# TensorE issue order for the next layer's first projections during the last hop of layers 0 and 1

A Trainium2 kernel in raw Bass, reviewed for correctness before it was run.

## The reference

~~~python
import numpy as np
import jax
import jax.numpy as jnp
def _softmax(x, axis=-1):
    return jax.nn.softmax(x, axis=axis)
def _gelu(x):
    return jax.nn.gelu(x, approximate=True)
def _silu(x):
    return jax.nn.silu(x)
def _sigmoid(x):
    return jax.nn.sigmoid(x)
def _layernorm(x, axis=-1, eps=1e-05):
    m = jnp.mean(x, axis=axis, keepdims=True)
    v = jnp.var(x, axis=axis, keepdims=True)
    return (x - m) / jnp.sqrt(v + eps)
def _scatter_add(tgt, idx, src, axis=0):
    return tgt.at[idx].add(src)
def _segment_sum(src, seg, n):
    return jax.ops.segment_sum(src, seg, n)
kernel_name = 'mk_gnn_resnorm_d1_gnn_r32_c59dbb'
def setup_inputs(seed: int=0):
    np.random.seed(seed)
    _w = jnp.asarray
    def _rec_inputs():
        import jax
        import jax.numpy as jnp
        _gk = jax.random.key(seed)
        x = -0.0003713 + 1 * jax.random.normal(jax.random.fold_in(_gk, 1), (3125, 256), jnp.float32)
        src = jax.random.randint(jax.random.fold_in(_gk, 2), (50000,), 0, 3125, jnp.int32)
        dst = jax.random.randint(jax.random.fold_in(_gk, 3), (50000,), 0, 3125, jnp.int32)
        _o = jnp.argsort(dst, stable=True)
        src = src[_o]
        dst = dst[_o]
        edge_type_8 = jax.random.randint(jax.random.fold_in(_gk, 12), (50000,), 0, 8, jnp.int32)
        return (x, src, dst, edge_type_8)
    x, src, dst, edge_type_8 = _rec_inputs()
    def _L0_gnn_setup():
        import jax, jax.numpy as jnp
        import numpy as np
        N, E = (50000, 25000)
        IN = HID = OUT = 256
        K = 3
        def _gcn_norm(edge_index, num_nodes):
            row, col = (edge_index[0], edge_index[1])
            deg = jax.ops.segment_sum(jnp.ones((edge_index.shape[1],), jnp.float32), col, num_segments=num_nodes)
            dis = jnp.where(deg > 0, jax.lax.rsqrt(jnp.maximum(deg, 1.0)), 0.0)
            return dis[row] * dis[col]
        def _tagconv(x, src, dst, norm, W, b):
            out = x @ W[0]
            h = x
            for k in range(1, K + 1):
                msg = norm[:, None] * h[src]
                h = jax.ops.segment_sum(msg, dst, num_segments=x.shape[0])
                out = out + h @ W[k]
            return out + b
        key = jax.random.key(seed)
        ks = jax.random.split(key, 9)
        s = 0.02
        return {'x': jax.random.normal(ks[0], (N, IN), dtype=jnp.float32), 'edge_index': jax.random.randint(ks[1], (2, E), 0, N, dtype=jnp.int32), 'edge_type': jax.random.randint(ks[2], (E,), 0, 8, dtype=jnp.int32), 'W1': jax.random.normal(ks[3], (K + 1, IN, HID), dtype=jnp.float32) * s, 'b1': jnp.zeros((HID,), dtype=jnp.float32), 'W2': jax.random.normal(ks[4], (K + 1, HID, HID), dtype=jnp.float32) * s, 'b2': jnp.zeros((HID,), dtype=jnp.float32), 'W3': jax.random.normal(ks[5], (K + 1, HID, OUT), dtype=jnp.float32) * s, 'b3': jnp.zeros((OUT,), dtype=jnp.float32)}
    _L0_gnn_all = _L0_gnn_setup()
    _L0_gnn_in = {k: v for k, v in _L0_gnn_all.items() if k in ('W1', 'b1', 'W2', 'b2', 'W3', 'b3')}
    del _L0_gnn_all
    return {'x': x, 'src': src, 'dst': dst, 'edge_type_8': edge_type_8, 'L0_gnn_W1': _L0_gnn_in['W1'], 'L0_gnn_b1': _L0_gnn_in['b1'], 'L0_gnn_W2': _L0_gnn_in['W2'], 'L0_gnn_b2': _L0_gnn_in['b2'], 'L0_gnn_W3': _L0_gnn_in['W3'], 'L0_gnn_b3': _L0_gnn_in['b3']}
def reference(x, src, dst, edge_type_8, L0_gnn_W1, L0_gnn_b1, L0_gnn_W2, L0_gnn_b2, L0_gnn_W3, L0_gnn_b3):
    import jax
    import jax.numpy as jnp
    def _L0_gnn_ref(x, edge_index, edge_type, W1, b1, W2, b2, W3, b3):
        import jax, jax.numpy as jnp
        import numpy as np
        N, E = (50000, 25000)
        IN = HID = OUT = 256
        K = 3
        def _gcn_norm(edge_index, num_nodes):
            row, col = (edge_index[0], edge_index[1])
            deg = jax.ops.segment_sum(jnp.ones((edge_index.shape[1],), jnp.float32), col, num_segments=num_nodes)
            dis = jnp.where(deg > 0, jax.lax.rsqrt(jnp.maximum(deg, 1.0)), 0.0)
            return dis[row] * dis[col]
        def _tagconv(x, src, dst, norm, W, b):
            out = x @ W[0]
            h = x
            for k in range(1, K + 1):
                msg = norm[:, None] * h[src]
                h = jax.ops.segment_sum(msg, dst, num_segments=x.shape[0])
                out = out + h @ W[k]
            return out + b
        src, dst = (edge_index[0], edge_index[1])
        norm = _gcn_norm(edge_index, x.shape[0])
        h = jax.nn.relu(_tagconv(x, src, dst, norm, W1, b1))
        h = jax.nn.relu(_tagconv(h, src, dst, norm, W2, b2))
        return _tagconv(h, src, dst, norm, W3, b3)
    edge_index = jnp.stack([src, dst])
    x = _layernorm(x + _L0_gnn_ref(x, edge_index, edge_type_8, L0_gnn_W1, L0_gnn_b1, L0_gnn_W2, L0_gnn_b2, L0_gnn_W3, L0_gnn_b3), axis=-1)
    return x
_drawn_inputs = setup_inputs
def setup_inputs(seed=0):
    import zlib
    import numpy as np
    out = dict(_drawn_inputs(seed))
    spreads = {'L0_gnn_b1': (0.0, 0.544), 'L0_gnn_b2': (0.0, 0.1), 'L0_gnn_b3': (0.0, 0.1)}
    factors = {'L0_gnn_W1': 3.608}
    for name, (base, spread) in spreads.items():
        noise = np.random.default_rng([zlib.crc32(name.encode()), seed]).standard_normal(out[name].shape)
        drawn = base * np.exp(spread * noise) if base else spread * noise
        out[name] = jnp.asarray(drawn.astype(out[name].dtype))
    for name, factor in factors.items():
        out[name] = (out[name] * factor).astype(out[name].dtype)
    return out
~~~

## The kernel before

This version passed the check below.

Parts that the change does not touch are left out, as marked.

~~~python
from contextlib import ExitStack
import concourse.bass as bass
from concourse import mybir
P = 128
N = 3125
E = 50000
F = 256
NT = 25
NP = NT * P
TAIL = N - (NT - 1) * P
EVEN = TAIL // 16 * 16
WIN = 128
GRAN = 16
GD = 5
GS = 4
GW = GS * GD
TD = 19
ND = TD * P
DENSE = [*range(TD), NT - 1]
TAILAT = (NT - 1) * P
BH = GS * -(-ND // GW)
BT = TAILAT // GD
NTB = -(-N // GD) - BT
NW = BH + NTB
NG = -(-NW // GS)
NC = BH * GD
TC = TAILAT - BT * GD
NQ = 3
QW = 5
QK = -(-BH // P)
HALF = 64
GH = 32
GV = 5
PG = 2
PW = PG * GV
PF = PW - 1
NPAIR = -(-(N - ND) // (PG * GH))
NE = NPAIR * PW
NR = NE + NTB
NHOP = 2 * (NT - 1 - TD)
NGA = NHOP * PF
NST = GV * (NT - TD)
LONG = ((0, 2), (0, 0), (1, 0))
WG = WIN // GRAN
FULL = (GV - 1) * WG
NSLOT, NFIRST = 24, 16
SGW = 18
FIRST = {3: 2, 5: 5, 6: 7, 8: 10, 9: 15, 11: 17, 12: 20, 14: 22, 15: 25, 16: 27, 18: 30}
STEPS = {2: 2, 4: 5, 6: 7, 8: 10, 10: 13, 12: 15, 14: 18, 16: 20, 18: 23, 19: 25}
JZ = 1536
HP = 125
HN = N // HP
HV = HN + 1
KQ = 2
QB = 2 * QW + 1
MID = (GD - 1) / 2
VALID = MID * MID + 0.5
KEYS = NT * GD
BV = 8
NB = -(-NW // BV)
NO = 3
CST = 22
SPREAD = 17
RULED = 24
OUTSIDE = 4096.0
LONGER = {2: 5, 4: 8, 5: 10, 7: 13, 8: 15, 10: 18, 12: 20, 14: 23, 15: 25, 17: 28, 18: 30}
LAST = {2: 2, 4: 5, 6: 7, 8: 10, 10: 13, 12: 15, 14: 18, 16: 20, 17: 22, 18: 25}
LAG = 3
TAILED = {14: 5, 15: 10, 16: 15, 17: 20}
LATER = (0, 2, 5, 9, 10, 15)
AHEAD = 9
BEHIND_P = {6: (4, 5), 7: (6,)}
KEYED = {("V", 0, 3, 5): 0, ("V", 0, 3, 15): 1}
BEHIND_V = {3: (0, 1), 5: (2, 3), 6: (4, 5), 7: (6,), 19: (7,), 21: (8,), 23: (9,), 24: (10,)}
SECOND = 11
MARKS = {("V", 0, 3, 1): 3, ("V", 0, 3, 3): 5, ("V", 0, 3, 5): 7, ("V", 0, 3, 9): 9, ("V", 0, 3, 18): 11, ("V", 0, 3, 22): 13}
SPLITS = {("V", 0, 3, 8): 3, ("V", 0, 3, 11): 4, ("V", 0, 3, 14): 5}
PAIRED = (6, 6, 2, 2)
MID_D, MID_G, LEAD = 8, 14, 16
NW1 = 6
AQ = (0, 1, 2)
VL = 2
RB = 4
SC = 64.0
SV = 16.0
EPS = 1e-5
XC = (0, 4, 8, 12, 17, 21, 25)
SX = 64.0
SW = 1024.0
NCH = -(-E // P)
PT = 9
LOW = 2.0 ** -5
HIGH = 60000.0
AMAX = 87.5
NAM = 4 * NT
ALU = mybir.AluOpType
ACT = mybir.ActivationFunctionType
AX = mybir.AxisListType
F32 = mybir.dt.float32
F16 = mybir.dt.float16
F8 = mybir.dt.float8e4
I32 = mybir.dt.int32
U8 = mybir.dt.uint8
def rows(t):
    return P if t < NT - 1 else TAIL
def dense(L, k):
    return DENSE[:TD] if (L, k) in LONG else DENSE
def sequence(L, k):
    most, last = [*range(NST - GV)], [*range(NST - GV, NST)]
    if (L, k) == (0, 2):
        return most[:2 * GV] + last + most[2 * GV:]
    return last + most if (L, k) in LONG else most
def schedule():
    out = [("P", 0, 3, t) for t in range(NT)]
    for L in range(3):
        for k in (2, 1, 0):
            done, at, turned, fresh = [], 0, 0, []
            steps = FIRST if (L, k) == (0, 2) else LONGER if (L, k) in LONG else LAST if (L, k) == (2, 0) else STEPS
            for i, t in enumerate(dense(L, k)):
                if L == 0:
                    if i + 1 < TD:
                        out.append(("S", 0, k, dense(L, k)[i + 1]))
                    elif i + 1 == len(dense(L, k)) and k > 0:
                        out.append(("S", 0, k - 1, DENSE[0]))
                    out += [("S", 0, k, tile_of(st)) for st in sequence(L, k)[at:steps.get(i, at)] if st % GV == 0]
                    if i == min(TAILED) - 1 and (L, k) not in LONG:
                        out.append(("S", 0, k, NT - 1))
                out.append(("P", L, k, t))
                if k == 0 and L < 2:
                    out += [("P", L + 1, 3, c) for c in fresh]
                    fresh = done[turned:]
                    out += [("T", L + 1, c) for c in fresh]
                    turned = len(done)
                done.append(t)
                for s in sequence(L, k)[at:steps.get(i, at)]:
                    out.append(("G", L, k, s))
                    if last_step(s):
                        out.append(("P", L, k, tile_of(s)))
                        done.append(tile_of(s))
                at = steps.get(i, at)
        if L < 2:
            out += [("P", L + 1, 3, c) for c in fresh]
            out += [(*what, c) for what in (("T", L + 1), ("P", L + 1, 3)) for c in done[turned:]]
    return out
def by_queue(L, t):
    return L > 0 and t not in (TD - 1, NT - 2)
def tile_of(s):
    return TD + s // GV
def last_step(s):
    return s % GV == GV - 1
def window(g, v):
    return g * GV + (v if g % PG == 0 else (v + 1) % GV)
def fetches(s):
    v, g = s % GV, P // GH * (s // GV)
    q = P // GH if tile_of(s) < NT - 1 else PG
    d = PF * (g // PG) + q * v
    if v < GV - 1:
        return [(d + j, window(g + j, v)) for j in range(q)]
    return [(d + j, window(g + PG * j, v)) for j in range(q // PG)]
def multiplied(s):
    v, g = s % GV, P // GH * (s // GV)
    q = P // GH if tile_of(s) < NT - 1 else PG
    share = PG if last_step(s) else 1
    d = PF * (g // PG) + q * v
    return [(d + j // share, window(g + j, v)) for j in range(q)]
def fetched(L, k):
    hops = [(a, b) for a in range(3) for b in (2, 1, 0)]
    before = hops[:hops.index((L, k))]
    return NGA * len(before) + PF * sum(hop in LONG for hop in before)
def ring(sched):
    slots, use, before = list(range(NFIRST)), {}, {}
    out = {}
    for L, k, s in (it[1:] for it in sched if it[0] == "G"):
        if (L, k) == (0, 1) and len(slots) == NFIRST:
            slots = list(range(NFIRST, NSLOT)) + slots
        for d, _ in fetches(s):
            b = slots.pop(0)
            slots.append(b)
            use[b] = use.get(b, 0) + 1
            out[fetched(L, k) + d] = (b, use[b], before.get(b))
            before[b] = (L, k, s)
    return out
def general_path(nc, x, edges, Ws, bb, vd, out, A8, bank, cst, dg, w, g, lnb, identf, onesf, S, s_msg):
# ... lines 184 to 203 left out
    def op(name, fn, inc=1):
        line.append((name, fn, inc))
    def loop(fns, lp):
        line.append(("loop", fns, lp))
    def opened(e):
        e.sem_inc(S["s_ld"], 1)
# ... lines 210 to 221 left out
    DG = bank[7]
    op("pe", lambda e: e.matmul(DG[:, 0:NT], oh[:, 0:P], oh[:, 0:NT], start=True, stop=False, skip_group_check=True))
    loops = [0]
    def deg_dve(e, i, n0):
# ... lines 226 to 229 left out
    def deg_pe(e, i, n0):
        e.wait_ge(S["s_lp"], i + n0 + 1)
        e.matmul(DG[:, 0:NT], oh[:, 0:P], oh[:, P:P + NT], start=False, stop=False,
                 skip_group_check=True).then_inc(S["s_ld"], 1)
    loop({"dve": deg_dve, "pe": deg_pe}, 0)
# ... lines 235 to 253 left out
    def project(L, k, t, acc, first):
        for c in range(2):
            op("pe", lambda e, c=c: e.matmul(acc, gTs[:, c, t * P:(t + 1) * P], Wf[:, c, k, :],
                                             start=(first and c == 0), stop=False, skip_group_check=True))
    def v_out(t, acc, b):
        op("dve", lambda e: e.tensor_scalar(wt, acc, cst[:, 0, t:t + 1], None, ALU.mult))
# ... lines 260 to 265 left out
    for L in range(3):
# ... lines 267 to 273 left out
        for k in (2, 1, 0):
            for q in range(NQ):
# ... lines 276 to 293 left out
                def hop_pe(e, i, n0, ms=s_msg[loops[0] - 1], tiles=tiles, accs=accs):
                    e.wait_ge(S["s_lp"], 2 * i + n0 + n0 - NCH + 2)
                    e.wait_ge(ms, i * 16 + 16)
                    for n, t in enumerate(tiles):
                        mm = e.matmul(accs[t], oh[:, n * P:(n + 1) * P], msg, start=False, stop=False,
                                      skip_group_check=True)
                    mm.then_inc(S["s_ld"], 1)
# ... lines 301 to 361 left out
def groups_of(i):
    last = [-1] + [(P * (j + 1) - 1) // GW for j in range(TD)] + [NG - 1]
    return list(range(last[i] + 1, last[i + 1] + 1)) if i < len(DENSE) else []
def trailing(sched, empty, split):
# ... lines 366 to 371 left out
    for it in sched:
        if it[0] == "G":
            continue
        if it[0] == "S":
            starts.append(it)
            continue
        if it[0] == "T":
            out.append(it)
            continue
        L, k, t = it[1:]
        if k == 2 and held:
            out.append(held)
            held = None
        if (L, k) == (0, 2):
            if t in dense(L, k):
                gs = [("B", gi) for gi in groups_of(DENSE.index(t) + 1)]
                for n, begun in enumerate(starts):
# ... lines 389 to 392 left out
                waiting = []
            waiting.append(it)
            continue
        if waiting:
# ... lines 397 to 399 left out
        starts = []
        out.append(it)
        if held:
            out.append(held)
        held = ("V",) + it[1:] if k > 0 else None
        if held and (L, k) != (0, 3):
            out.append(held)
            held = None
    return out
def bass_tag_gnn_layernorm(nc, x, xt, table, heads, edges, Ws, bs, vd, vh, out):
    SCHED = schedule()
# ... lines 411 to 414 left out
    for it in SCHED:
        if it[0] == "T":
            turn_no[it[1:]] = len(turn_no)
            numbers = x_no if by_queue(*it[1:]) else t_no
            numbers[it[1:]] = len(numbers)
        elif it[0] == "S":
            s_no[it[1:]] = len(s_no)
        elif it[0] == "G":
            if not last_step(it[3]):
                steps += 1
# ... lines 425 to 431 left out
    RING = ring(SCHED)
    HOPS = [(L, k) for L in range(3) for k in (2, 1, 0)]
# ... lines 434 to 439 left out
    with ExitStack() as ctx:
        def sb(name, shape, dt):
            return ctx.enter_context(nc.sbuf_tensor(name, shape, dt))
        def ps(name, shape, dt):
            return ctx.enter_context(nc.psum_tensor(name, shape, dt))
        def sem(name):
            return ctx.enter_context(nc.semaphore(name))
        A8 = sb("A8", [P, NT, NC], F8)
        AT = sb("AT", [P, NT, TC + HALF], F16)
        V = [sb(f"V{i}", [P, NT, 512], F16) for i in range(2)]
        SG = sb("SG", [P, NE, GH], F8)
        KS = sb("KS", [P, NR], I32)
        KD = sb("KD", [P, NR], F16)
# ... lines 453 to 457 left out
        GB = sb("GB", [P, NSLOT, 512], F16)
# ... lines 459 to 488 left out
        OB = w1[:, 0:NO * P * BV].rearrange("p (r u j v) -> p r u j v", r=NO, u=BV // VL, v=VL)
        iotaB = w1[:, 3072:3072 + P * VL].rearrange("p (j v) -> p j v", v=VL)
        KKb = w1[:, 3328:3328 + QK * P]
        OK = g2[:, 0:NO * KEYS * BV].rearrange("p (r u j v) -> p r u j v", r=NO, u=BV // VL, v=VL)
# ... lines 493 to 497 left out
        OH = v0[0:HP, 6400:6400 + HV * HALF].rearrange("p (u j v) -> p u j v", u=U2, v=VL)
        OQ = v0[0:HP, 8192:8192 + HV * QB].rearrange("p (u j v) -> p u j v", u=U2, v=VL)
        OG = v0[0:HP, 8704:8704 + HV * 4 * NPAIR].rearrange("p (u j v) -> p u j v", u=U2, v=VL)
# ... lines 501 to 508 left out
        G = g1[:, 8960:8960 + 4 * P * (QW + 1)].bitcast(I32).rearrange("p (q s e) -> p q s e", q=QW + 1, s=2)
# ... lines 510 to 517 left out
        for e, (L, k, t) in p_of.items():
            few = (L, k) == (0, 2) or (L, k) == (0, 3) and not 10 <= t < 17
            if (L, k) == (0, 3) and t < len(PAIRED):
                b = PAIRED[t]
            elif (L, k, t) == (0, 2, 0) or k < 3 and t not in dense(L, k):
                b = 7
            elif k < 3 and t == NT - 1:
                b = 6
                free.append(free.pop(free.index(b)))
            else:
                b = next(i for i in free if (not few or i < 5) and (i < 6 or k == 3 or (L, k) in LONG))
                free.remove(b)
                free.append(b)
            bank_of[e] = b
            before = [f for f in range(e) if bank_of[f] == b]
# ... lines 533 to 535 left out
        PB = [bank[bank_of[e]] for e in range(len(p_of))]
# ... lines 537 to 542 left out
        TB = bank[3:5]
        CB = bank[3]
        BB = bank[5:7]
# ... lines 546 to 549 left out
        S = {n: sem(n) for n in names}
# ... lines 551 to 814 left out
        def _(act):
# ... lines 816 to 860 left out
            def columns(gi):
# ... lines 862 to 865 left out
                act.activation(to.rearrange("p a (g w) -> p a g w", w=GD),
                               BB[gi % 2][:, 0:n * KEYS].rearrange("p (g a w) -> p a g w", a=NT, w=GD),
                               ACT.Copy, saturate=False).then_inc(S["s_ev"], 1)
            def last_rows(i):
                act.wait_ge(S["s_ev"], groups_of(i)[-1] + 1)
                if i == TD:
                    act.wait_ge(S["s_at0"], 1)
                    act.activation(AT[HALF:P, NT - 1, :], AT[0:HALF, NT - 1, :], ACT.Copy,
                                   scale=1.0 / SC).then_inc(S["s_at"], 1)
                    return
                act.activation(A8[HALF:P, NT - 1, i * P:(i + 1) * P], A8[0:HALF, NT - 1, i * P:(i + 1) * P], ACT.Copy,
                               scale=1.0 / SC, saturate=False).then_inc(S["s_at"], 1)
            def scaled(ms):
                act.wait_ge(S["s_nr"], turn(ms[0]) + 1)
# ... lines 880 to 884 left out
            for it in trailing(SCHED, 0, 2):
# ... lines 886 to 964 left out
                if k > 0:
                    sc = cst[0:r, 0, t:t + 1]
                elif L < 2:
                    sc = 1.0 / SV
                else:
# ... lines 970 to 990 left out
        def _(pe):
# ... lines 992 to 996 left out
            def build(gi):
# ... lines 998 to 1003 left out
                for k in range(min(GS, NW - gi * GS)):
                    vis = GS * gi + k
                    b = vis // BV
                    if k == 0 or vis % BV == 0:
                        pe.wait_ge(S["s_ob"], 2 * b + 2)
                    mm = pe.matmul(BB[gi % 2][:, k * KEYS:(k + 1) * KEYS], OB[:, b % NO, vis % BV // VL, :, vis % VL],
# ... lines 1010 to 1054 left out
            def selected():
                pe.wait_ge(S["s_rl"], 16)
                pe.wait_ge(S["s_dg"], 2)
                pe.matmul(bank[7][0:NR, 0:8], ruled, identf[0:8, 0:8], start=True, stop=False, skip_group_check=True)
                pe.wait_ge(S["s_pc"], RULED)
                pe.wait_ge(S["s_cp5"], 1)
                for j in range(4):
                    mm = pe.matmul(bank[7][0:NR, 4 + j:5 + j], mine[:, j, :], found[:, :], start=False, stop=(j == 3),
                                   skip_group_check=True)
                mm.then_inc(S["s_gc"], 1)
# ... lines 1065 to 1086 left out
            def tail(L, k, acc):
                t, at = NT - 1, (NT - 1) * P
                hi, lo = acc[0:HALF, 0:F], acc[HALF:P, 0:F]
                for c in range(2):
                    pe.matmul(hi, gT[:, t, c, 0, 0:HALF], Whl[:, L % 2, c, k, 0:F], start=(c == 0),
                              stop=(k == 3 and c == 1), skip_group_check=True)
                    pe.matmul(lo, gT[:, t, c, 0, 0:HALF], Whl[:, L % 2, c, k, F:512], start=(c == 0), stop=False,
                              skip_group_check=True)
                for c in range(2):
                    mm = pe.matmul(lo, gT[:, t, c, 1, 0:HALF], Whl[:, L % 2, c, k, 0:F], start=False,
                                   stop=(k == 3 and c == 1), skip_group_check=True)
                return mm
            def project(L, k, t, acc):
                for c in range(2):
                    pe.matmul(acc[:, :], gT[:, t, c, 0, :], Whl[:, L % 2, c, k, :], start=(c == 0), stop=False,
                              skip_group_check=True)
                    mm = pe.matmul(acc[:, F:512], gT[:, t, c, 1, :], Whl[:, L % 2, c, k, 0:F], start=False,
                                   stop=(k == 3 and c == 1), skip_group_check=True)
                return mm
            def started(k, t):
# ... lines 1107 to 1116 left out
                for c in range(2):
                    pe.matmul(high, gT[:, t, c, 0, 0:r], Whl[:, 0, c, k, low], start=(c == 0), stop=False,
                              skip_group_check=True)
                    if t == NT - 1:
                        pe.matmul(acc[HALF:P, 0:F], gT[:, t, c, 0, 0:r], Whl[:, 0, c, k, F:512], start=(c == 0),
                                  stop=False, skip_group_check=True)
                for c in range(2):
                    mm = pe.matmul(acc[0:r, 0:F], gT[:, t, c, 1, 0:r], Whl[:, 0, c, k, 0:F], start=False, stop=False,
                                   skip_group_check=True)
                mm.then_inc(S["s_pj"], 1)
            def gather(L, k, st):
# ... lines 1128 to 1130 left out
                if st % GV == 0 and L == 0:
                    pe.wait_ge(S["s_pm"], s_no[(L, k, t)] + 1)
                elif st % GV == 0:
                    emptied(p_of[user[e]])
                    if t == NT - 1:
# ... lines 1136 to 1138 left out
                for j, (d, p) in enumerate(multiplied(st)):
# ... lines 1140 to 1143 left out
                    if t == NT - 1:
                        for m in range(2):
                            at = HALF * m + GH * j
                            mm = pe.matmul(acc[at:at + GH, 0:F], SG[:, p, :], GB[:, slot, F * m:F * (m + 1)],
                                           start=False, stop=last_step(st), skip_group_check=True)
                        continue
                    mm = pe.matmul(acc[GH * j:GH * j + GH, :], SG[:, p, :], GB[:, slot, :], start=False,
                                   stop=last_step(st), skip_group_check=True)
                mm.then_inc(S["s_ps" if last_step(st) else "s_gm"], 1)
            def tail_blocks(L, k, first, last):
# ... lines 1154 to 1163 left out
                for a in range(first, last):
                    pe.matmul(acc[0:HALF, 0:F], AT[:, a, TC:TC + HALF], src[:, a, 0:F], start=False, stop=False,
                              skip_group_check=True)
                    pe.matmul(acc[HALF:P, 0:F], AT[:, a, TC:TC + HALF], src[:, a, F:512], start=False,
                              stop=(a == NT - 2), skip_group_check=True)
            def work(it, within={}):
                if it[0] == "G":
                    gather(*it[1:])
                    return
                if it[0] == "S":
                    started(*it[2:])
                    return
                if it[0] == "T":
                    _, L, t = it
                    if by_queue(L, t):
                        return
                    j = t_no[(L, t)]
                    pe.wait_ge(S["s_g"], j + 1)
                    if j >= 2:
                        pe.wait_ge(S["s_tl"], j - 1)
                    elif j == 1:
                        pe.wait_ge(S["s_s5"], 2)
                    else:
                        pe.wait_ge(S["s_kb"], QK // KQ)
                    for c in range(2):
                        at = 2 + j % 2
                        mm = pe.transpose(TB[j % 2][:, c * P:(c + 1) * P], g[:, at, c * P:(c + 1) * P],
                                          identf[:, :])
                    mm.then_inc(S["s_tp"], 1)
                    return
                _, L, k, t = it
                e = pe_no[(L, k, t)]
                if k < 3 and t not in dense(L, k):
                    reckon(L, k, t)
                    return
                if (L, k) == (0, 3):
                    first_projection(t)
                    if t == 15:
                        swapped(1)
                    if t == NT - 2:
                        turned()
                    return
                if L == 0 and (k == 3 or t < NT - 1):
                    pe.wait_ge(S["s_pm"], s_no[(L, k, t)] + 1)
                elif e in user and (k == 3 or t < NT - 1):
                    emptied(p_of[user[e]])
                if (L, k, t) == (0, 1, 0):
                    pe.wait_ge(S["s_ev"], NG)
                if L and (k, t) == (3, 0):
                    pe.wait_ge(S["s_wq"], NW1 + 8 * L)
                if k == 3 and by_queue(L, t):
                    pe.wait_ge(s_xt[n_of[(L - 1, 0, t)] % 2], landings(L, t))
                elif k == 3:
                    pe.wait_ge(S["s_tl"], t_no[(L, t)] + 1)
                acc = PB[e]
                if L > 0 and (k == 3 or t < NT - 1):
                    mm = tail(L, k, acc) if t == NT - 1 else project(L, k, t, acc)
                if k < 3 and t == NT - 1:
                    src = V[vbuf[(L, k + 1)]]
                    for place in sorted(within):
                        for other in within[place]:
                            work(other)
                    tail_blocks(L, k, max(TAILED.values()), NT - 1)
                    mm = pe.matmul(acc[0:HALF, 0:F], AT[:, NT - 1, TC:TC + HALF], src[:, NT - 1, 0:F], start=False,
                                   stop=True, skip_group_check=True)
                elif k < 3:
                    src = V[vbuf[(L, k + 1)]]
                    coming = groups_of(t + 1) if (L, k) == (0, 2) else []
                    if (L, k) == (0, 2):
                        pe.wait_ge(S["s_ev"], groups_of(t)[-1] + 1)
                    for n, a in enumerate(order[(L, k + 1)] if t == 0 else range(NT)):
                        for other in within.get(n, ()):
                            work(other)
                        if (L, k, t) == (0, 2, 0):
                            for gi in coming[(n - SECOND) // 2:(n - SECOND) // 2 + 1] if n >= SECOND and (n - SECOND) % 2 == 0 else ():
                                build(gi)
                        elif n % 3 == 0 and n // 3 < len(coming):
                            build(coming[n // 3])
                        if t == 0:
                            pe.wait_ge(S["s_v"], v_no[(L, k + 1, a)] + 1)
                        if a < NT - 1:
                            mm = pe.matmul(acc[:, :], A8[:, a, t * P:(t + 1) * P], src[:, a, :], start=False,
                                           stop=(n == NT - 1), skip_group_check=True)
                            continue
                        if (L, k) == (0, 2):
                            pe.wait_ge(S["s_at"], t + 1)
                        mm = pe.matmul(acc[:, 0:F], A8[:, a, t * P:(t + 1) * P], src[:, a, 0:F], start=False,
                                       stop=(n == NT - 1), skip_group_check=True)
                mm.then_inc(S["s_ps"], 1)
                reckon(L, k, t)
            def reckon(L, k, t):
                if (L, k, n_of[(L, k, t)]) == (2, 0, 13):
                    pe.wait_ge(S["s_ck"], 1)
                    pe.transpose(CB[0:17, 0:P], chk[:, 0:17], identf[:, :]).then_inc(S["s_pk"], 1)
                if (L, k, n_of[(L, k, t)]) == (2, 0, 19):
                    pe.wait_ge(S["s_ck"], 2)
                    pe.matmul(CB[0:1, 128:130], onesf[:, 0:1], chk[:, 34:36], start=True, stop=True)
                    pe.matmul(CB[0:1, 130:131], onesf[0:17, 0:1], chk[0:17, 21:22], start=True, stop=True)
                    pe.matmul(CB[0:1, 131:132], onesf[:, 0:1], chk[:, 22:23], start=True,
                              stop=True).then_inc(S["s_pk"], 1)
            within, starts, hop_over = {}, [], False
            for it in SCHED:
                k, t = (3, it[2]) if it[0] == "T" else it[2:]
                if it[0] == "P" and k < 3:
                    hop_over = k == 0 and t == order[(it[1], 0)][-1]
                if k == 3 and it[1] == 0 and t >= AHEAD:
                    within.setdefault(t - AHEAD, []).append(it)
                elif k == 3 and it[1] > 0 and hop_over:
                    within.setdefault(LATER[sum(map(len, within.values()))], []).append(it)
                elif it[0] == "S":
                    place = MID_G if starts else LEAD if it[1:] == (0, 2, DENSE[1]) else MID_D
                    starts.append(it)
                    within.setdefault(place, []).append(it)
                elif it[0] == "P" and (starts or (k, t) == (2, 0)):
                    work(it, within)
                    within, starts = {}, []
                elif it[:3] != ("P", 0, 3) or t >= 6:
                    work(it)
                if it[0] == "P" and k < 3 and t in TAILED and (it[1], k) not in LONG:
                    ends = [0, *TAILED.values()]
                    at = list(TAILED).index(t)
                    tail_blocks(it[1], k, ends[at], ends[at + 1])
                if it[:3] == ("P", 0, 3):
                    for gi in BEHIND_P.get(t, ()):
                        build(gi)
                    if t == 7:
                        started(2, 0)
            ending(pe, "pe", told(pe))
        @block.vector
        def _(dve):
            kk = 0
            def link(ins):
                nonlocal kk
                kk += 1
                ins.then_inc(S["s_wk"], 1)
                dve.wait_ge(S["s_wk"], kk)
            dve.memset(hI[:, HN:HV], 0).then_inc(S["s_hs"], 1)
            dve.wait_ge(S["s_h"], 16)
            dve.wait_ge(S["s_hs"], 1)
            link(dve.tensor_scalar(hm, hI, 3277.0, None, ALU.mult))
            dve.tensor_scalar(hp, hm, 14, HALF - 1, ALU.logical_shift_right, ALU.bitwise_and).then_inc(S["s_hs"], 1)
            dve.tensor_scalar(hq, hm, 20, None, ALU.logical_shift_right).then_inc(S["s_hs"], 1)
            dve.wait_ge(S["s_hs"], 2)
            dve.tensor_copy(hpf, hp).then_inc(S["s_hs"], 1)
            dve.wait_ge(S["s_hs"], 3)
            dve.tensor_copy(hqf, hq).then_inc(S["s_hs"], 1)
            dve.tensor_scalar(hs, hI, float(-JZ), 0.0, ALU.add, ALU.add).then_inc(S["s_hs"], 1)
            dve.wait_ge(S["s_cst"], 3)
            dve.wait_ge(S["s_hs"], 5)
            def headed(ap, u0, u1, n):
                return (ap.rearrange("p (u v) -> p u v", v=VL)[:, u0:u1, :].unsqueeze(2)
                        .broadcast_to([HP, u1 - u0, n, VL]))
            def marks(ap, u0, u1, n):
                return ap[0:HP, 0:n, :].unsqueeze(1).broadcast_to([HP, u1 - u0, n, VL])
            dve.tensor_tensor(OQ, marks(iotaQ, 0, U2, QB), headed(hqf, 0, U2, QB), ALU.is_gt).then_inc(S["s_oh"], 1)
            for u0, u1 in ((0, U2 // 2), (U2 // 2, U2)):
                dve.tensor_tensor(OH[:, u0:u1], marks(iotaB, u0, u1, HALF), headed(hpf, u0, u1, HALF),
                                  ALU.is_equal).then_inc(S["s_oh"], 1)
            dve.wait_ge(S["s_cnt"], 1)
            dve.tensor_copy(upto, bank[0][0:HALF, 0:QB]).then_inc(S["s_up"], 1)
            dve.wait_ge(S["s_cnt"], 2)
            dve.tensor_scalar(idx[:, 0:QW], bank[7][:, 0:QW], -1.0, 0.0, ALU.add, ALU.max).then_inc(S["s_idx"], 1)
            dve.wait_ge(S["s_cst"], 12)
            dve.wait_ge(S["s_hs"], 6)
            dve.tensor_tensor(OG, marks(iotaG, 0, U2, 4 * NPAIR), headed(hs, 0, U2, 4 * NPAIR),
                              ALU.is_gt).then_inc(S["s_og"], 1)
            dve.wait_ge(S["s_whi"], 1)
            dve.scalar_tensor_tensor(Whl[:, 0, :, 3, F:512], W3, SW, Whl[:, 0, :, 3, 0:F], ALU.mult,
                                     ALU.subtract).then_inc(S["s_wl"], 1)
            def x_low(c):
                dve.wait_ge(S["s_xh"], c + 1)
                (high, xs), (low, _) = x_part(c, 0), x_part(c, 1)
                dve.scalar_tensor_tensor(low, xs, SX, high, ALU.mult, ALU.subtract).then_inc(S["s_xd"], 1)
            def w_low(u, low, scratch):
                dve.wait_ge(S["s_wi"], 2 * u + 2)
                dve.scalar_tensor_tensor(low, xr[:, u % RB, :], SV * SC, scratch, ALU.mult,
                                         ALU.subtract).then_inc(S["s_wq"], 1)
            for c in range(2):
                x_low(c)
            def distance(q):
                dve.wait_ge(s_gl[q], 16)
                dve.tensor_tensor(gf[:, q * P:(q + 1) * P], G[:, q, 1, :], thr[:, 1, q:q + 1].broadcast_to([P, P]),
                                  ALU.subtract).then_inc(S["s_dl"], 1)
                dve.wait_ge(S["s_dl"], q + 1)
            def degrees(q):
                for i in range(GD):
                    at = 3072 + (GD * (q - len(AQ)) + i) * P
                    last = dve.tensor_scalar(v0[:, at:at + P], gf[:, q * P:(q + 1) * P], i - MID, None, ALU.is_equal,
                                             ALU.add, accum_out=dgw[:, q, i:i + 1])
                return last
            def keyed(c, half):
                n = KQ * P
                def part(ap, at):
                    return ap[:, at:at + n].rearrange("p (q e) -> p q e", q=KQ)
                s_ = G[:, KQ * c:KQ * (c + 1), 0, :]
                ai, bi = part(wf.bitcast(I32), 2 * n * c), part(wf.bitcast(I32), 2 * n * c + n)
                kf, sq, dl = part(wf, 2 * n * c), part(wf, 2 * n * c + n), part(gf, n * c)
                if not half:
                    link(dve.tensor_scalar(bi, s_, P - 1, None, ALU.bitwise_and))
                    link(dve.tensor_scalar(ai, s_, 7, None, ALU.logical_shift_right))
                    link(dve.tensor_copy(part(keys[c], n), bi))
                    return
                link(dve.tensor_tensor(sq, dl, dl, ALU.mult))
                link(dve.scalar_tensor_tensor(kf, ai, float(GD), dl, ALU.mult, ALU.add))
                dve.scalar_tensor_tensor(part(keys[c], 0), sq, VALID, kf, ALU.max, ALU.add).then_inc(S["s_ki"], 1)
            def kept(c):
                n = KQ * P
                dve.wait_ge(S["s_kt"], c + 1)
                dve.tensor_scalar(KKb[:, n * c:n * (c + 1)], TB[0][:, 0:n], MID - VALID, None,
                                  ALU.add).then_inc(S["s_kb"], 1)
            dve.wait_ge(S["s_cst"], 15)
            distance(0)
            for u in range(2):
                w_low(u, Whl[:, 0, u % 2, 2, F:512], g[:, 2 + u % 2, :])
            distance(1)
            keyed(0, 0)
# ... lines 1380 to 1415 left out
            def onehots(gi):
                nonlocal nb
                while nb < NB and BV * nb <= GS * (gi + 1) - 1:
# ... lines 1419 to 1424 left out
                    U = BV // VL
# ... lines 1426 to 1432 left out
            def chosen(c):
# ... lines 1434 to 1436 left out
                dve.tensor_tensor(SG[:, p0:p1, :], iotaB[:, 0:GH, 0].unsqueeze(1).broadcast_to([P, p1 - p0, GH]),
                                  KD[:, p0:p1].unsqueeze(2).broadcast_to([P, p1 - p0, GH]),
                                  ALU.is_equal, saturate=False).then_inc(S["s_s5"], 1)
            dve.wait_ge(S["s_b"], 48)
            nst = nam = 0
# ... lines 1442 to 1446 left out
            def verdict(part):
                if part == 0:
                    verdict_maxima()
                elif part == 1:
                    verdict_ranges()
                else:
# ... lines 1453 to 1456 left out
            def verdict_maxima():
# ... lines 1458 to 1469 left out
                dl_(dve.tensor_reduce(chk[:, 32:33], t1[:, 0, P:P + n], AX.X, ALU.add))
                dl_(dve.tensor_reduce(chk[:, 33:34], dg[:, 0, 0:TD], AX.X, ALU.add))
                dl_(dve.tensor_tensor(chk[:, 22:23], chk[:, 32:33], chk[:, 33:34], ALU.add))
                dl_(dve.tensor_reduce(chk[:, 36:37], ast[:, :], AX.X, ALU.max))
# ... lines 1474 to 1501 left out
            for it in trailing([it for it in SCHED if it[0] != "S"], 4, 6):
# ... lines 1503 to 1587 left out
                if k > 0:
# ... lines 1589 to 1591 left out
                    dve.scalar_tensor_tensor(hi, hi, cst[0:r, 1, t:t + 1], lt, ALU.mult,
                                             ALU.add).then_inc(S["s_d1"], 1)
                elif L < 2:
                    earlier = order[(L, 0)][n - 2] if n > 1 else 0
                    dve.wait_ge(S["s_a1"], e - NT + 1)
# ... lines 1597 to 1664 left out
def kernel(**inputs):
# ... lines 1666 to 1668 left out
    from concourse.bass_utils import run_bass_kernel_spmd as _run
    nc = _bacc.Bacc("TRN2", target_bir_lowering=False, num_devices=1)
    src = _np.asarray(inputs["src"])
    dst = _np.asarray(inputs["dst"])
# ... lines 1673 to 1687 left out
    ap = {k: nc.dram_tensor("in_" + k, v.shape, _mybir.dt.from_np(v.dtype), kind="ExternalInput").ap()
          for k, v in arrays.items()}
    out = nc.dram_tensor("out_0", (N, F), _mybir.dt.float32, kind="ExternalOutput").ap()
    vd = [nc.dram_tensor(f"vd{i}", (NP, F), _mybir.dt.float32, kind="Internal").ap() for i in range(2)]
    vh = [nc.dram_tensor(f"vh{i}", (TAILAT + HALF, 2 * F), _mybir.dt.float16, kind="Internal").ap() for i in range(2)]
# ... lines 1693 to 1697 left out
~~~

## The change

In the last hop of layers 0 and 1, the projections `("P", L + 1, 3, c)` used to run back to back after each dense tile. The change spreads them through the next dense tile's block loop, at source blocks 6, 12 and 18 (`APART`). Each projection then gets more time for its transposed input to land and its PSUM bank to be emptied, while TensorE stays busy with adjacency matmuls. Projections that fall due at the hop's last dense tile keep their old place.

~~~diff
--- before.py
+++ after.py
@@ -68,8 +68,9 @@
 LAG = 3
 TAILED = {14: 5, 15: 10, 16: 15, 17: 20}
 LATER = (0, 2, 5, 9, 10, 15)
 AHEAD = 9
+APART = (6, 12, 18)
 BEHIND_P = {6: (4, 5), 7: (6,)}
 KEYED = {("V", 0, 3, 5): 0, ("V", 0, 3, 15): 1}
 BEHIND_V = {3: (0, 1), 5: (2, 3), 6: (4, 5), 7: (6,), 19: (7,), 21: (8,), 23: (9,), 24: (10,)}
 SECOND = 11
@@ -1260,24 +1261,28 @@
                     pe.matmul(CB[0:1, 128:130], onesf[:, 0:1], chk[:, 34:36], start=True, stop=True)
                     pe.matmul(CB[0:1, 130:131], onesf[0:17, 0:1], chk[0:17, 21:22], start=True, stop=True)
                     pe.matmul(CB[0:1, 131:132], onesf[:, 0:1], chk[:, 22:23], start=True,
                               stop=True).then_inc(S["s_pk"], 1)
-            within, starts, hop_over = {}, [], False
+            within, starts, hop_over, apart, reached = {}, [], False, 0, 0
             for it in SCHED:
                 k, t = (3, it[2]) if it[0] == "T" else it[2:]
                 if it[0] == "P" and k < 3:
                     hop_over = k == 0 and t == order[(it[1], 0)][-1]
+                    reached = t if t in dense(it[1], k) else reached
                 if k == 3 and it[1] == 0 and t >= AHEAD:
                     within.setdefault(t - AHEAD, []).append(it)
                 elif k == 3 and it[1] > 0 and hop_over:
                     within.setdefault(LATER[sum(map(len, within.values()))], []).append(it)
+                elif it[0] == "P" and k == 3 and it[1] > 0 and reached < TD - 1:
+                    within.setdefault(APART[apart], []).append(it)
+                    apart += 1
                 elif it[0] == "S":
                     place = MID_G if starts else LEAD if it[1:] == (0, 2, DENSE[1]) else MID_D
                     starts.append(it)
                     within.setdefault(place, []).append(it)
-                elif it[0] == "P" and (starts or (k, t) == (2, 0)):
+                elif it[0] == "P" and k < 3 and t in dense(it[1], k) and (starts or apart or (k, t) == (2, 0)):
                     work(it, within)
-                    within, starts = {}, []
+                    within, starts, apart = {}, [], 0
                 elif it[:3] != ("P", 0, 3) or t >= 6:
                     work(it)
                 if it[0] == "P" and k < 3 and t in TAILED and (it[1], k) not in LONG:
                     ends = [0, *TAILED.values()]
~~~

## The check

The check is the build for the chip, then a run in the instruction-level simulator with its race detector on. The run must end, and the outputs must be finite and agree with the reference within bounds. The ways it can end:

A. it passes
B. a data race: two accesses to the same memory (SBUF, PSUM or DRAM) that nothing orders, a PSUM bank conflict among them
C. a semaphore race: a wait that different increments can meet, or an increment or clear that is not ordered with a wait and can change what the wait sees
D. deadlock or hang: instructions wait on each other for ever, whether the build finds the cycle, the simulator stops, or the run times out
E. NaN or inf turns up in an output or on the way
F. wrong values: finite, but they differ from the reference by more than the check allows
G. a read of memory that was never written or still holds another tile's data, or an access out of bounds
H. the build refuses the kernel: no space, an operand or instruction that the hardware rules do not allow, or a check of the builder such as low-precision accumulation
I. the chip stops the program with an error

## The review, before the run

**Placement logic.** At most two projections become due per dense tile. For example, `done[turned:]` is `[2, 24]` after tile 24 finishes. So `APART[apart]` uses at most index 1 of 3, and `apart` is cleared at each dense `P`. No index error.

**Hand-over to the next hop.** `reached < TD - 1` sends the projections due after tile 18 straight to `work(it)`. `within` is therefore empty when `hop_over` begins. Five items then use `LATER[0..4]`, as before. No projection is dropped or doubled.

**The tightened `work(it, within)` condition.** Gather-finished tiles such as `("P", 0, 0, 24)` are not in `dense(0, 0)`. They fall to `work(it)`, which only calls `reckon`. The pending `within` survives to the next dense tile. `("P", 0, 2, 0)` and `("P", 1, 2, 0)` still match through `starts` or `(2, 0)`. Fine.

**Operand lifetimes.** `gT[:, c]` of layer L+1 is still needed by later hops, and nothing rewrites `Whl[:, L % 2, c, 3]` of layer L+1 before these projections have run, so reading them later is safe.

**Bank reuse and deadlock.** Banks rotate least recently used, and gather tiles here use bank 7. No start at place 8 or 14 should need a bank whose last user is a projection pending at place 12. `emptied` for a gather's first step refers to a gather tile finished at least two dense tiles earlier, after which the deferred projections have run. No cycle found.

**Completion counts on `s_ps`: the least trusted place.** Dense tiles and projections end with `mm.then_inc(S["s_ps"], 1)`. A gathered tile increments the same semaphore in its last step: `mm.then_inc(S["s_ps" if last_step(st) else "s_gm"], 1)`. One counter serves every accumulation, so a consumer must wait for its own position. Positions are the `e` of `pe_no`/`p_of`, evidently assigned in `SCHED` order, and the diff leaves them alone. Previously every increment came in that order.

`schedule()` appends the projections before the `G` steps of the same dense tile. The change defers the projections but runs `G` at once. For layer 0, `k == 0`, each earlier hop holds 25 accumulations, so the numbers are:

- `P(0,0,2)` has e = 77.
- `P(1,3,0)` has e = 78.
- `P(0,0,24)` has e = 79, its increment coming from gather step 29.
- `P(0,0,3)` has e = 80.

`LONGER[2] = 5` runs steps 25 to 29 right after dense tile 2. The old increment order was 77, 78, 79, 80. The new order is 77, 79, 78, 80, because `P(1,3,0)` now sits at block 6 of `P(0,0,3)`.

`trailing` skips `G` and keeps `P(1,3,0)` and its `V` ahead of `P(0,0,24)`. The consumer of e = 78 is therefore released by the gather's increment. It reads `PB[78]` before TensorE has written it, getting the bank's previous contents. TensorE then writes that bank during `P(0,0,3)`.

Nothing holds that write behind the read. `emptied(p_of[user[e]])` concerns the bank's earlier user. The `s_pm` wait for tile 3 concerns an earlier start, and the `s_xt` wait concerns the input. So an evacuation read and a TensorE write share a bank unordered. The Trainium skill's PSUM page says such accesses must be guarded by bank and quadrant.

The swap repeats wherever a gathered tile finishes with a projection pending: dense tiles 2, 5, 8, 12 and 15, in both (0,0) and (1,0). That is ten times.

**Nature of the failure.** All these increments come from TensorE in program order, so the wait is met by a definite but wrong increment. That makes it a data race, not an ambiguous semaphore. The totals still match and no cycle was found, so a hang is not expected. With no detector, stale projections could enter V and give wrong values.

**What could save it.** The omitted consumer waits would have to be numbered by actual TensorE order. Nothing visible suggests that; `dve.wait_ge(S["s_a1"], e - NT + 1)` also counts by `e`.

Chances: A 9%, B 75%, C 3%, D 4%, E 1%, F 6%, G 1%, H 0.5%, I 0.5%.

Forecast: B.

## The result

The version failed with a data race.

~~~text
PsumBankConflict: PSUM bank conflict (core 0): Activation READ(pb0) and the earlier PE WRITE(pb0) both use PSUM bank 0, partitions 0-31, and nothing orders them: the earlier instruction is PE instruction #2292 and engine Activation is only synchronized with PE instructions through #2282. Two engines may not access one 2048-byte PSUM bank within the same 32-partition quadrant at the same time, reads included and whether or not their bytes overlap (here partitions 0-127 on PE and 0-127 on Activation): the bank is one single-ported RAM per partition and the hardware does not arbitrate. On trn2 the NEFF runs to completion and NRT reports TRAINIUM_NC_ERROR_TYPE_PSUM_COLLISION (NRT_EXEC_COMPLETED_WITH_ERR, code 1004), a colliding read can return corrupted data and a colliding Activation or DVE write is mostly dropped; measured for every pairing of a PE write, an Activation read or write and a DVE read or write in one block, clean across quadrants and across banks. Order the two with a semaphore wait, or put them on different banks. (neuron-cc's scheduler fences such pairs, in a pass concourse does not run; Tile serializes the accesses to each PSUM bank.)
Prior Instruction I-10233 :  PE Matmult out=[dt.float32@pb0_set+256:[[512, 128], [1, 256]]] in=[dt.float16@Whl_set+7680:[[8192, 128], [1, 256]], dt.float16@gT_set+384:[[12800, 128], [1, 128]]] start_tensor_calc=False stop_tensor_calc=True tile_size=(128, 128) tile_position=(0, 0)  update:S[s_ps]++1
Current Instruction I-5716 : ACT Activation wait:S[s_d1]>=50 out=[dt.float32@t1_set+512:[[1024, 128], [1, 256]]] in=[dt.float32@pb0_set+256:[[512, 128], [1, 256]], 0, dt.float32@cst_set:[[200, 128], [1, 1]], 0] func=ActivationFunctionType.Copy  update:S[s_a1]++1
~~~

## The repair

A later version passed the same check. Against the failing version:

~~~diff
--- before.py
+++ after.py
@@ -121,30 +121,34 @@
                 if L == 0:
                     if i + 1 < TD:
                         out.append(("S", 0, k, dense(L, k)[i + 1]))
                     elif i + 1 == len(dense(L, k)) and k > 0:
                         out.append(("S", 0, k - 1, DENSE[0]))
                     out += [("S", 0, k, tile_of(st)) for st in sequence(L, k)[at:steps.get(i, at)] if st % GV == 0]
                     if i == min(TAILED) - 1 and (L, k) not in LONG:
                         out.append(("S", 0, k, NT - 1))
                 out.append(("P", L, k, t))
+                late = []
                 if k == 0 and L < 2:
-                    out += [("P", L + 1, 3, c) for c in fresh]
+                    late = [("P", L + 1, 3, c) for c in fresh]
+                    if i == TD - 1:
+                        out, late = out + late, []
                     fresh = done[turned:]
                     out += [("T", L + 1, c) for c in fresh]
                     turned = len(done)
                 done.append(t)
                 for s in sequence(L, k)[at:steps.get(i, at)]:
                     out.append(("G", L, k, s))
                     if last_step(s):
                         out.append(("P", L, k, tile_of(s)))
                         done.append(tile_of(s))
                 at = steps.get(i, at)
+                out += late
         if L < 2:
             out += [("P", L + 1, 3, c) for c in fresh]
             out += [(*what, c) for what in (("T", L + 1), ("P", L + 1, 3)) for c in done[turned:]]
     return out
 def by_queue(L, t):
     return L > 0 and t not in (TD - 1, NT - 2)
 def tile_of(s):
     return TD + s // GV
 def last_step(s):
~~~

## Why

**The lines.** The change defers each projection of the next layer that falls due before dense tile 18 into the next dense tile, through `within.setdefault(APART[apart], []).append(it)`. It leaves `schedule()` alone, and that still emits `out += [("P", L + 1, 3, c) for c in fresh]` ahead of the same tile's gather steps. The gather steps are not deferred. The last step of a gathered tile increments the same semaphore as a projection: `mm.then_inc(S["s_ps" if last_step(st) else "s_gm"], 1)`.

**Which instructions collided.** The reported matmul can be decoded from its operands.
- `Whl_set+7680` is 4096 + 2048 + 1536, so `L % 2` is 1, `c` is 1 and `k` is 3.
- `gT_set+384` is `t` 0, `c` 1, low half.
- `pb0_set+256` is `acc[:, F:512]`.

This is the last matmul of `project(1, 3, 0, acc)`, the projection `("P", 1, 3, 0)`. The Activation reads the same 256 columns and scales them by `cst` at offset 0. That fits `sc = cst[0:r, 0, t:t+1]` with `t` 0, so it is the evacuation of the same projection.

**Order of events.** The passes (0,3), (0,2) and (0,1) hold 75 accumulations, numbered from 0. `P(0,0,0)` and `P(0,0,1)` take 75 and 76. In schedule order the next are:
- `P(0,0,2)`, number 77
- `P(1,3,0)`, number 78
- `P(0,0,24)`, number 79
- `P(0,0,3)`, number 80

`LONGER[2] = 5` places gather steps 25 to 29 after dense tile 2, and step 29 finishes tile 24. TensorE now increments in the order 77, 79, 78, 80, because number 78 sits at source block 6 of `P(0,0,3)`. The 79th increment, which should announce the projection, comes from the gather.

The message agrees with this count. Between step 29's last matmul and the reported one stand source blocks 0 to 5 (six matmuls) and then the four matmuls of `project`. Ten instructions separate #2282 from #2292. Activation was thus synchronized up to the gather's increment and no further. Counting only matmuls is an inference, but the fit is exact.

Deferral alone does not disturb this order. Where no gathered tile finishes in between, the projection still ends before the next dense tile's own increment, so the order holds.

**The repair.** `late` collects the projections, and `out += late` puts them after the gather steps. The schedule now reads `P(0,0,2)`, gather steps, `P(0,0,24)`, `P(1,3,0)`, `P(0,0,3)`. The gathered tile becomes number 78 and the projection 79, which is the order in which TensorE increments. `trailing` takes its order from the same list, so the consumers follow it too. This cures the cause, since the evacuation's count again means its own accumulation. It does not merely quiet the check. `APART`, `reached` and the narrower `work(it, within)` condition all remain, so the deferral itself can stay once the numbering follows it.

The branch `if i == TD - 1: out, late = out + late, []` keeps the projections at dense tile 18 in their old place. The issue loop does not defer those, because `reached < TD - 1` is false there, so their increments already follow the old order. The repair without that branch is not run. The move of the projections past the `T` items comes with the same edit, and nothing shown makes it part of the cure.

**Not settled.** The consumers' waits on `s_ps` are in omitted lines. That they count by schedule position is inferred from the message and from the repair. The run stopped at its first conflict, so the nine other places that the schedule predicts are not run in the failing version.

## On a chip

The fault can do harm on a chip, since the evacuation may read bank 0 before or while TensorE writes the projection. The Trainium skill's PSUM page says that such accesses to one bank and quadrant are not arbitrated, that they raise `PSUM_COLLISION`, and that colliding reads mostly return wrong data. Whether the two meet in time on silicon is not shown.

## The review in hindsight

The review was right. The deciding step set the order in which `schedule()` numbers the accumulations against the order in which TensorE increments `s_ps`: "The new order is 77, 79, 78, 80". It noticed that `G` items run at once while projections are deferred, and that a gather's last step shares the counter. It also named the first place, `P(1,3,0)` behind dense tile 2, and that is the projection the tool reported.

Its choice of data race over semaphore race also held. All the increments come from one engine in program order, so the wait is met by a definite increment that belongs to another accumulation.

One statement went too far. "It reads `PB[78]` before TensorE has written it" is put as a certainty. The missing order only permits that, and the tool lists the TensorE write as the earlier access. The conflict is the same either way.

## What to carry to other kernels

When one engine's work is moved, and other engines wait on a shared completion counter by position, compare the new order of increments with the order that the positions assume. Every kind of work that increments the counter belongs in that list, including work that was not moved. Equal totals prove nothing here: two swapped increments leave the sum right and release a reader for the wrong accumulation. Here the repair moved the items in the list that the engines number from, so that the numbers follow the issue order again. Bank reuse and operand lifetimes still have to be checked for the new place.
